# A change to a kernel

A Trainium2 kernel in raw Bass. Each change is traced through the code before it is run; then its result is given, and at the end why.

## The inputs

The reference program's inputs, by name, type and shape:

~~~text
x: float32 [3125, 256]
src: int32 [100000]
dst: int32 [100000]
edge_attr_3: float32 [100000, 3]
edge_attr_4: float32 [100000, 4]
edge_attr_8: float32 [100000, 8]
edge_weight: float32 [100000]
L0_gnn_W6: float32 [256, 256]
L0_gnn_b6: float32 [256]
L0_gnn_W7: float32 [256, 256]
L0_gnn_b7: float32 [256]
L0_gnn_Wp: float32 [256, 256]
L0_gnn_bp: float32 [256]
L1_gnn_w1_s: float32 [64, 64]
L1_gnn_w1_v: float32 [64, 64]
L1_gnn_wsc_s: float32 [64, 64]
L1_gnn_wsc_v: float32 [64, 64]
L1_gnn_w2_s: float32 [128, 64]
L1_gnn_w2_v: float32 [128, 64]
L1_gnn_fc_w1: float32 [8, 64]
L1_gnn_fc_w2: float32 [64, 64]
L1_gnn_fc_w3: float32 [64, 256]
L1_gnn_g_s: float32 [64]
L1_gnn_g_v: float32 [64]
L2_gnn_W: float32 [256, 256]
L2_gnn_a_src: float32 [8, 32]
L2_gnn_a_dst: float32 [8, 32]
L2_gnn_edge_W: float32 [256, 3]
L2_gnn_edge_b: float32 [256]
L2_gnn_bias: float32 [256]
L3_gnn_W: float32 [256, 256]
L3_gnn_b: float32 [256]
~~~

## The kernel

This version passes the check below. Parts that the changes do not touch are left out, as marked.

~~~python
from contextlib import ExitStack
import numpy as np
import concourse.bass as bass
from concourse import mybir
F32, I32, BF16 = mybir.dt.float32, mybir.dt.int32, mybir.dt.bfloat16
ALU, ACT, AX = mybir.AluOpType, mybir.ActivationFunctionType, mybir.AxisListType
def up(n, m):
    return -(-n // m) * m
P = 128
N, E, D = 3125, 100000, 256
NB = -(-N // P)
NPAD = NB * P
LAST = N - (NB - 1) * P
BJ = 16
EJ = up(-(-E // P), BJ)
EF = E - (P - 1) * EJ
PADS = EJ - EF
H, HD = 8, 32
MUL = 64
NCD = up((E + (P - 1) * NB) // P, 8)
GS = 2
NUS = up((E + (GS * P - 1) * NB) // (GS * P), 16)
NCS = NUS * GS
RD, RS = 8, 16
D_IDX, D_DL, D_W, D_EA, D_ONE, D_DST = 0, 1, 2, 3, 6, 7
NO_DST = 4095.0
S_IDX, S_SL, S_SH, S_EA = 0, 1, 2, 6
TW = D + H
BIG = float(2.0 ** 100)
# ... lines 30 to 33 left out
    def n(self, k):
        return self.base + k
# ... lines 36 to 40 left out
    def s(self, c, ring):
        return self.sems[c % ring]
    def n(self, c, ring):
        return self.base[c % ring] + 16 * (c // ring + 1)
# ... lines 45 to 47 left out
class Numbers:
    def __init__(self, eng, regs, row, top):
        self.eng, self.regs, self.row, self.top, self.first = eng, regs, row, top, None
    def at(self, i):
# ... lines 52 to 54 left out
        return self.eng.snap(self.regs[i % 16], min_val=0, max_val=self.top)
def program(nc, t, out):
    with ExitStack() as ctx:
        v, a, pe, g, sp = nc.vector, nc.scalar, nc.tensor, nc.gpsimd, nc.sync
# ... lines 59 to 63 left out
        def again(old, count):
            new = Signal(old.s)
            new.over(old.base + count)
            return new
# ... lines 68 to 73 left out
        ps = [ctx.enter_context(nc.psum_tensor(f"bank{i}", [P, 512], F32))[:, :] for i in range(8)]
        rec_d_dram, rec_s_dram = dram("rec_d", (P * NCD + PADS, RD)), dram("rec_s", (P * NCS + PADS, RS))
        key_dram = dram("key_dram", (EJ, P))
# ... lines 77 to 80 left out
        weights_dram = dram("weights_dram", (NCS, P, D))
        din_dram = dram("din_dram", (NB, P))
        ew_dram = dram("ew_dram", (4, D))
        JD, JS = up(NCD, P) // P, up(NUS, P) // P
        blk_d_dram, blk_s_dram = dram("blk_d_dram", (P, JD), I32), dram("blk_s_dram", (P, JS), I32)
        dl_dram, ea_dram = dram("dl_dram", (NCD, P), BF16), dram("ea_dram", (9, NCD, P), BF16)
        ident, iota = sb("ident", P), sb("iota", P)
        lane = sb("lane", 1)
        rec_d = sb("rec_d_sb", NCD * RD)
        big = sb("big", NCS * RS)
        acc = sb("acc", 2 * NCD * H)
        x = sb("x_res", NB * D)
        norm = sb("norm", max(NCD, NCS))
        idx_s, sl_s = sb("idx_s", NCS, I32), sb("sl_s", NCS)
# ... lines 95 to 110 left out
        def lanes(col, n, k):
            return col.rearrange("p (n o) -> p n o", o=1).to_broadcast([col.shape[0], n, k])
        def rows(row, n, k):
            return row.rearrange("p (o k) -> p o k", o=1).to_broadcast([row.shape[0], n, k])
        def two(name):
            return t[name].rearrange("(k p) n -> p k n", p=P)
        def everywhere(name, n):
            return t[name].rearrange("(o n) -> o n", o=1).to_broadcast([P, n])
        def by_rank(table):
            rows_in = table.shape[0] - PADS
            return table[0:rows_in].rearrange("(p c) r -> p (c r)", p=P)
# ... lines 122 to 142 left out
        NBATCH = EJ // BJ
# ... lines 144 to 151 left out
        ranked_hot, step_done, prefix_kept = (again(blocks_hot, 2 * NBATCH), again(blocks_counted, NBATCH),
                                                signal("prefix_kept"))
        lanes_turned, lanes_hot = signal("lanes_turned"), signal("lanes_hot")
        picks_done, bcast_used = signal("picks_done"), again(blocks_summed, NBATCH)
        rows_ready, fields_staged = signal("rows_ready"), signal("fields_staged")
        bcast_in = slots("bcast_in", 2)
        numbers_ready, numbers_out, numbers_in = signal("numbers_ready"), signal("numbers_out"), signal("numbers_in")
        scattered_s, scattered_d, deg_kept = signal("scattered_s"), signal("scattered_d"), signal("degrees_kept")
# ... lines 160 to 174 left out
        snap = [take((BJ + 1) * NB).rearrange("p (j k) -> p j k", j=BJ + 1) for _ in range(2)]
        hot_b = [h.rearrange("p j k -> p (j k)") for h in hot_hi]
        behind = snap[0][:, 0:BJ, :].rearrange("p j k -> p (j k)")
# ... lines 178 to 188 left out
        cnt_lo = [[r.bitcast(BF16).rearrange("p (j k) -> p j k", j=BJ) for r in half[0:2]]
                  for half in (cnt_first, cnt_second)]
        cnt_w = [[r.bitcast(BF16).rearrange("p (j s k) -> p j s k", j=BJ, s=4) for r in half[2:4]]
                 for half in (cnt_first, cnt_second)]
        stage_s = acc[:, 0:EJ * RS].rearrange("p (j r) -> p j r", r=RS)
        stage_d = x[:, 0:EJ * RD].rearrange("p (j r) -> p j r", r=RD)
        bcast = [cut(ring, k * BJ * P, BJ * P, BJ, P) for k in range(2)]
# ... lines 196 to 213 left out
        HT = BJ // 2
        lane_hot = [[cut(wts, k * HT * P, HT * P, HT, P) for k in range(2)],
                    [r.rearrange("p (j e) -> p j e", j=HT) for r in cnt_first[0:2]]]
        left = wts[:, 0:EJ]
        o = 2 * HT * P
# ... lines 219 to 225 stand in the diff
        o = 2 * P
        nodes, start = small[:, o:o + NB], small[:, o + NB:o + 2 * NB]
        o += 2 * NB
# ... lines 229 to 233 left out
        pad_s, pad_d = sl_s[:, 0:NCS], norm[:, 0:NCD]
        counted = ring[:, 0:JD * NB]
        number_s, number_d = deg_d[:, 0:JS], deg_d[:, JS:JS + JD]
# ... lines 237 to 242 stand in the diff
            g.iota(lane, [[0, 1]], base=0, channel_multiplier=1,
                   allow_small_or_imprecise_dtypes=True).then_inc(made.s, 1)
            g.memset(pad_s, 0.0).then_inc(made.s, 1)
            g.memset(pad_d, 0.0).then_inc(made.s, 1)
            g.wait_ge(made.s, 4)
            g.memset(pad_s.rearrange("p (c r) -> p c r", r=RS)[:, :, S_SL], -1.0).then_inc(made.s, 1)
# ... lines 249 to 255 left out
            for k, (stage, table, landed) in enumerate(((stage_s, rec_s_dram, scattered_s),
                                                        (stage_d, rec_d_dram, scattered_d))):
                g.wait_ge(fields_staged.s, k + 1)
                for j in range(EJ):
                    if k == 0 and j % EH == 0:
                        g.wait_ge(attrs_staged.s, 4 * (j // EH + 1))
                    if j % BJ == 0:
                        g.wait_ge(rows_ready.s, k * NBATCH + j // BJ + 1)
# ... lines 264 to 278 left out
        def prepare_sync():
# ... lines 280 to 286 left out
            sp.dma_start(rec_s_dram[0:P * NCS].rearrange("(p n c) r -> p n (c r)", p=P, n=RS),
                         rows(pad_s, RS, NCS)).then_inc(prefilled.s, 16)
# ... lines 289 to 293 left out
                    load_lanes(buf.rearrange("p j k -> p (j k)"), name, part * EH, EH, attrs_in)
            sp.wait_ge(key_kept.s, 1)
            sp.dma_start(key_dram[0:6 * P].rearrange("(g j) p -> j g p", g=6),
# ... lines 297 to 308 stand in the diff
                sp.dma_start(table, buf).then_inc(numbers_out.s, 16)
                sp.wait_ge(numbers_out.s, 16 * (n + 1))
                sp.dma_start(row[0:1, 0:length], table.rearrange("(o p) j -> o (p j)", o=1)).then_inc(numbers_in.s, 16)
        def prepare_scalar():
# ... lines 313 to 315 left out
            for part in range(QUARTERS):
                js = slice(part * EH, (part + 1) * EH)
                landed += 16 * 3 * (3 if part * EH < EF else 2)
                a.wait_ge(attrs_in.s, landed)
                a.copy(stage_s[:, js, S_SH:S_SH + 4], ea4_raw).then_inc(attrs_staged.s, 1)
                a.copy(stage_s[:, js, S_EA:S_EA + 8], ea8_raw).then_inc(attrs_staged.s, 1)
                a.copy(stage_d[:, js, D_EA:D_EA + 3], ea3_raw).then_inc(attrs_staged.s, 1)
# ... lines 323 to 333 stand in the diff
                pe.matmul(ps[0][:, 0:BJ * NB], ones_b, hot_b[b % 2],
                          start=(b == 0), stop=(b == NBATCH - 1)).then_inc(blocks_counted.s, 1)
        def places_tensor(b):
            pe.wait_ge(blocks_hot.s, NBATCH + b + 1)
            if b >= 2:
                pe.wait_ge(rows_ready.s, b - 1)
# ... lines 340 to 342 left out
        def count_tensor(b):
            for k in range(2):
                pe.wait_ge(counted_hot.s, 2 * b + k + 1)
                for q in range(BJ):
                    ins = pe.matmul(counts[k], cnt_lo[b % 2][k][:, q, :],
                                    cnt_w[b % 2][k][:, q].rearrange("p s k -> p (s k)"),
                                    start=(b == 0 and q == 0), stop=(b == NBATCH - 1 and q == BJ - 1))
# ... lines 350 to 355 left out
        def rank_tensor(b):
            nk = BJ + 1
            pe.wait_ge(ranked_hot.s, ranked_hot.n(b + 1))
# ... lines 359 to 365 stand in the diff
                pe.matmul(bank[:, (q + 1) * NB:nk * NB].rearrange("p (j k) -> p j k", j=BJ - q),
                          hot_lo[b % 2][:, q, :], rows(hot_hi[b % 4][:, q, :], BJ - q, NB),
                          start=False, stop=(q == BJ - 1))
            if b >= 1:
                pe.wait_ge(lanes_hot.s, b)
            for half in range(2):
                for q in range(HT):
                    ins = pe.transpose(hot_bank[half][:, q * P:(q + 1) * P], hot_lo[b % 2][:, half * HT + q, :],
                                       ident_b)
            ins.then_inc(step_done.s, 1)
# ... lines 376 to 384 stand in the diff
            pe.wait_ge(consts.s, 2)
            blocks_tensor()
            pe.wait_ge(keys_ready.s, 1)
            for q in range(7):
                width = min(P, EJ - q * P)
                ins = pe.transpose(key_bank[q // 4][0:width, (q % 4) * P:(q % 4 + 1) * P],
                                   key_f[:, q * P:q * P + width], ident)
            ins.then_inc(key_turned.s, 1)
            for b in range(NBATCH + 2):
                if b < NBATCH:
# ... lines 395 to 397 left out
                if b >= 2:
                    ins = count_tensor(b - 2)
                    if b - 2 in (NBATCH - 3, NBATCH - 1):
                        ins.then_inc(counted_used.s, 1)
            start_tensor()
            pe.wait_ge(rows_ready.s, NBATCH)
            for b in range(NBATCH + 1):
                if b < NBATCH:
# ... lines 406 to 412 stand in the diff
        def blocks_vector(b, pass_i):
            at_b = pass_i * NBATCH + b
            if pass_i == 0:
# ... lines 416 to 421 left out
        def block_starts_vector():
            v.wait_ge(blocks_counted.s, NBATCH)
            drained(v.tensor_reduce(units, ps[0][:, 0:BJ * NB].rearrange("p (k j) -> p k j", k=NB), AX.X, ALU.add))
            unit_starts(GS * P, units, ends_s)
            drained(v.tensor_scalar(base, firsts, float(GS * P), None, ALU.mult))
        def block_places_vector(b):
            js = slice(b * BJ, (b + 1) * BJ)
# ... lines 429 to 435 left out
            table_rows(0, js, b, NCS)
        def count_vector(k, b):
            js, hi = slice(b * BJ, (b + 1) * BJ), hot_hi[2 + k]
            v.tensor_tensor(cnt_lo[b % 2][k], rows(iota_p, BJ, P), lanes(key_lo[k][:, js], BJ, P), ALU.is_equal)
            drained(v.tensor_tensor(hi, rows(iota_p[:, 0:NB], BJ, NB), lanes(key_hi[k][:, js], BJ, NB), ALU.is_equal))
            v.tensor_tensor(cnt_w[b % 2][k], hi.rearrange("p j (o k) -> p j o k", o=1).to_broadcast([P, BJ, 4, NB]),
                            w_part[:, :, js].rearrange("p s (j o) -> p j s o", o=1).to_broadcast([P, BJ, 4, NB]),
# ... lines 443 to 447 left out
        def unit_starts(unit, counted_edges, ends):
            drained(v.tensor_scalar(units_i, counted_edges, float(unit - 1), None, ALU.add))
            drained(v.tensor_scalar(units_i, units_i, unit.bit_length() - 1, None, ALU.logical_shift_right))
            drained(v.tensor_copy(units, units_i))
            drained(v.tensor_tensor_scan(ends, units, zeros.to_broadcast([P, NB]), 0.0, ALU.add, ALU.add))
            drained(v.tensor_tensor(firsts, ends, units, ALU.subtract))
        def start_vector():
# ... lines 455 to 458 left out
            drained(v.tensor_scalar(start, firsts, float(P), None, ALU.mult))
            v.tensor_tensor(start, start, ps[0][:, 4 * NB:5 * NB], ALU.add).then_inc(start_ready.s, 1)
        def rank_vector(b):
            js = slice(b * BJ, (b + 1) * BJ)
            if b >= 2:
                v.wait_ge(step_done.s, step_done.n(b - 1))
# ... lines 465 to 467 left out
            v.wait_ge(bcast_in.s(b, 2), bcast_in.n(b, 2))
            for q in range(BJ):
                at_q = (b % 4) * BJ + q
                ins = v.scalar_tensor_tensor(out=bcast[b % 2][:, q, :], in0=bcast[b % 2][:, q, :],
                                             scalar=key_f[:, b * BJ + q:b * BJ + q + 1], in1=lower_p,
                                             op0=ALU.is_equal, op1=ALU.mult, accum_out=earlier[:, at_q:at_q + 1])
            ins.then_inc(bcast_used.s, 1)
        def rows_vector(b):
# ... lines 476 to 482 stand in the diff
        def table_rows(k, js, b, chunks):
            drained(v.tensor_copy(place_i, place))
            v.tensor_scalar(place_j, place_i, P - 1, None, ALU.bitwise_and)
# ... lines 486 to 489 left out
            if padded < BJ:
                n = BJ - padded
                drained(v.tensor_scalar(place[:, 0:n], iota[:, 0:n], float(P * chunks + b * BJ + padded - EF), pad_lane,
                                       ALU.add, ALU.mult))
                drained(v.tensor_tensor(place_hi[:, padded:BJ], place_hi[:, padded:BJ], place[:, 0:n], ALU.add))
            v.scalar_tensor_tensor(out=row_of[k][:, js], in0=place_lo, scalar=float(chunks), in1=place_hi,
                                   op0=ALU.mult, op1=ALU.add).then_inc(rows_ready.s, 1)
        def bucket_numbers(nb, j, number, ends, out_i):
# ... lines 498 to 500 left out
            return v.tensor_scalar(out_i[:, 0:j], bucket_of[:, 0:j], float(nb - 1), None, ALU.min)
# ... lines 502 to 517 left out
        def prepare_vector():
# ... lines 519 to 528 left out
            v.tensor_scalar(ident, iota, lane[:, 0:1], None, ALU.is_equal)
            v.tensor_scalar(before, iota, lane[:, 0:1], None, ALU.is_gt)
            v.tensor_scalar(at_or_behind, iota, lane[:, 0:1], -1.0, ALU.is_le, ALU.mult)
            v.tensor_scalar(pad_lane, lane, float(P - 1), None, ALU.is_equal)
# ... lines 533 to 538 left out
            for b in range(NBATCH):
# ... lines 540 to 550 left out
            for q in range(7):
                width = min(P, EJ - q * P)
                ins = v.tensor_copy(turned_key[0:width, q * P:(q + 1) * P],
                                    key_bank[q // 4][0:width, (q % 4) * P:(q % 4 + 1) * P])
            ins.then_inc(key_kept.s, 1)
            for b in range(NBATCH + 2):
                if b < NBATCH:
                    blocks_vector(b, 1)
                if 1 <= b <= NBATCH:
# ... lines 560 to 562 left out
                if b == NBATCH + 1:
                    v.wait_ge(counted_used.s, 1)
                if b >= 2:
                    for k in range(2):
                        count_vector(k, b - 2)
            v.wait_ge(counted_used.s, 2)
# ... lines 569 to 579 stand in the diff
            bucket_numbers(NB, JD, number_d, ends_d, block_i).then_inc(numbers_ready.s, 1)
            v.drain()
            v.tensor_copy(deg_d, deg_d_first)
            v.drain().then_inc(deg_kept.s, 1)
        o = 0
        rec_b = cut(acc, o, 3 * P, 3, P)
        o += 3 * P
        rec_t = cut(acc, o, 2 * P, 2, P)
        o += 2 * P
        h1 = cut(acc, o, 2 * 512, 2, 512)
        o += 2 * 512
        h2 = cut(acc, o, 2 * 512, 2, 512)
        o += 2 * 512
        RW = 16
        w_out = cut(acc, o, RW * D, RW, D)
        o += RW * D
        fc1 = cut(acc, o, 512, 4, P)
        o += 512
        fc2, fc3 = acc[:, o:o + P], acc[:, o + P:o + P + D]
# ... lines 599 to 602 left out
        fc_zeroed, fc_in, fc_scaled = signal("fc_zeroed"), signal("fc_in"), signal("fc_scaled")
        rec_b_in, w_stored = slots("rec_b_in", 3), slots("w_stored", 2)
        rec_turned, rec_kept = signal("rec_turned"), signal("rec_kept")
        first_done, first_act = signal("first_done"), signal("first_act")
        second_done, second_act = signal("second_done"), signal("second_act")
# ... lines 608 to 614 stand in the diff
            v.wait_ge(fc_in.s, 16 * 18)
# ... lines 616 to 624 stand in the diff
                sp.dma_start(fc1[k * RS + S_EA:k * RS + S_EA + 8, k // 2, (k % 2) * MUL:(k % 2) * MUL + MUL],
                             t["L1_gnn_fc_w1"]).then_inc(fc_in.s, 16)
            for k in range(2):
                sp.dma_start(fc2[k * MUL:(k + 1) * MUL, k * MUL:(k + 1) * MUL],
                             t["L1_gnn_fc_w2"]).then_inc(fc_in.s, 16)
# ... lines 630 to 738 stand in the diff
        v.wait_ge(numbers_in.s, 32)
        meet()
# ... lines 741 to 777 left out
        def linear_tensor(view, weight, width=D):
            for n in range(NB + 2):
                if n < NB:
                    if n >= 4:
                        pe.wait_ge(col_kept.s, col_kept.n(n - 3))
                    for k in range(2):
                        ins = pe.transpose(ps[n % 4][:, k * P:(k + 1) * P], view[:, n, k * P:(k + 1) * P], ident)
# ... lines 785 to 794 left out
        def linear_keep(b):
# ... lines 796 to 798 left out
            a.copy(turned[:, b % 4, :], ps[b % 4][:, 0:D]).then_inc(col_kept.s, 1)
# ... lines 800 to 827 left out
        NT = up(NCD, P) // P
# ... lines 829 to 836 left out
        def rows_tensor():
            pe.wait_ge(rec_in.s, 16)
            for f, where in enumerate(row_fields):
                for g_i in range(NT):
                    c0 = last_chunk(g_i)
                    ins = pe.transpose(ps[2 * f + g_i // 4][:, g_i % 4 * P:(g_i % 4 + 1) * P],
                                       recd3[:, c0:c0 + P, where], ident)
                ins.then_inc(rows_turned.s, 1)
        def rows_vector_parts():
            for f in range(4):
# ... lines 847 to 851 left out
                for lo, hi, bank in halves:
                    ins = v.tensor_copy(part[:, 0, lo:hi], bank[:, 0:hi - lo])
                then_v(ins)
                if f < 3:
                    for lo, hi, bank in halves:
                        ins = v.tensor_tensor(row_left[:, lo:hi], bank[:, 0:hi - lo], part[:, 0, lo:hi], ALU.subtract)
# ... lines 858 to 873 left out
        def first_sync():
# ... lines 875 to 880 left out
            sp.dma_start(rec_d, by_rank(rec_d_dram)).then_inc(rec_in.s, 16)
# ... lines 882 to 950 left out
        def first_scalar():
            for n in range(NCD + 12):
# ... lines 953 to 959 left out
                if c >= 0:
# ... lines 961 to 966 left out
                    ins = a.mul(onehot[:, c % 16, :], dst_hot[c // 8 % 4][:, c % 8, :], norm[:, c:c + 1])
# ... lines 968 to 1047 left out
        recs3 = cut(big, 0, NCS * RS, NCS, RS)
# ... lines 1049 to 1052 left out
        def second_sync():
            sp.wait_ge(table_out.s, table_out.n(0))
            sp.dma_start(big[:, 0:NCS * RS], by_rank(rec_s_dram)).then_inc(rec_in.s, 16)
# ... lines 1056 to 1122 left out
        def y_scalar():
            for b in range(NB):
# ... lines 1125 to 1127 left out
                a.copy(turned1[0:MUL, b % 2, :], ps[b % 2][0:MUL, :]).then_inc(col_kept.s, 1)
# ... lines 1129 to 1167 left out
        def third_sync():
# ... lines 1169 to 1175 left out
            for c in range(NCS):
                if c >= W1:
                    sp.wait_ge(mixed.s, c - W1 + 1)
                sp.dma_start(w_rows[:, c % W1, :], weights_dram[c]).then_inc(w_rows_in.s(c, W1), 16)
# ... lines 1180 to 1199 left out
        def third_scalar():
            a.wait_ge(keys_kept.s, 1)
            for n in range(NCS + 7):
# ... lines 1203 to 1213 left out
                if 0 <= c < NCS:
# ... lines 1215 to 1218 left out
                    if c % 4 == 3:
                        then_a(ins)
                        a.activation(hot, hot, ACT.Relu, bias=1.0, scale=-1.0).then_inc(hot_made.s, 1)
# ... lines 1222 to 1301 left out
        def output_scalar():
            root_scalar(dn)
            for n in range(NB + 2):
                if n < NB:
# ... lines 1306 to 1309 left out
                    a.copy(turned_x[0:MUL, n % 2, :], ps[4 * (n % 2) + 1][0:MUL, :]).then_inc(col_kept.s, 1)
# ... lines 1311 to 1394 left out
        def attention_tensor():
            pe.wait_ge(weights_in.s, weights_in.n(0))
            for ki in range(2):
                for ko in range(2):
                    ins = pe.transpose(ps[4 + ki][:, ko * P:(ko + 1) * P], w_att[:, ko, ki * P:(ki + 1) * P], ident)
# ... lines 1400 to 1408 left out
            for k, flag in enumerate((flag0, flag1)):
                for half in range(2):
                    ins = pe.matmul(ps[2 * k + half][:, 0:CH], flag, dst[:, half * CH:(half + 1) * CH],
                                    start=True, stop=True)
            ins.then_inc(ends_spread.s, 1)
        def attention_scalar():
            for n in range(NB + 3):
# ... lines 1416 to 1418 left out
                if b >= 0:
                    a.wait_ge(col_product.s, col_product.n(b + 1))
                    a.copy(source[:, b, :], ps[4 + b % 4][:, 0:TW])
                    a.copy(heads[:, b, 0, :], ps[4 + b % 4][:, H:LW2]).then_inc(source_kept.s, 1)
            a.drain().then_inc(table_ready.s, 1)
            a.wait_ge(ends_spread.s, ends_spread.n(1))
            for k, buf in enumerate((first_bc, last_bc)):
                for half in range(2):
                    a.copy(buf[:, half * CH:(half + 1) * CH], ps[2 * k + half][:, 0:CH]).then_inc(ends_kept.s, 1)
        def attention_vector():
# ... lines 1429 to 1431 left out
            then_v(v.tensor_scalar(last_lane, lane, float(P - 1), None, ALU.is_equal))
# ... lines 1433 to 1449 left out
            for b in range(NB):
# ... lines 1451 to 1454 left out
                if b % 5 == 4:
                    five, left5 = slice(b - 4, b + 1), piece_left[:, (b - 4) % 10:(b - 4) % 10 + 5, :]
# ... lines 1457 to 1461 left out
            for j in range(3):
                rows_j = slice(j * 32, j * 32 + 32)
# ... lines 1464 to 1469 left out
        def attention_constants_vector():
            v.tensor_reduce(ones_row, ident[:, 9:9 + 3 * 32].rearrange("p (j k) -> p j k", j=3)[:, :, 0], AX.X, ALU.add)
# ... lines 1472 to 1493 left out
            then_v(v.tensor_reduce(hmask, ident.rearrange("p (c h) -> p h c", h=H), AX.X, ALU.add))
            v.tensor_reduce(cmask, ident.rearrange("p (c h) -> p c h", h=H), AX.X, ALU.add)
# ... lines 1496 to 1521 left out
        hots_made, heads_done, enc_done = again(mixed, NCS), again(dotted, NCS), again(reduced, NCS)
        made_heads, added_logits = again(scaled_y, NCS), again(mids_v, NUS)
        logits_kept, logits_turned, turns_made = again(rec_turned, NG), again(rec_kept, NG), again(first_done, NG)
        turns_kept, maxed, max_turned = again(first_act, NG), again(second_done, NG), again(second_act, NG)
        picked_ends, max_kept = again(third_done, NCS), again(w_kept, NCS)
        nodes_spread, enc_kept = again(rows_ready, 2 * NBATCH), again(hot_made, 0)
# ... lines 1528 to 1536 left out
        def logits_sync():
            for n in range(-16, NCD):
                if n % 16 == 0:
                    i = n // 16 + 1
                    if i < NBT:
# ... lines 1542 to 1544 left out
                        sp.dma_start(hot_n[:, i % 3, 0:nc_i * P], dl_dram[16 * i:16 * i + nc_i]
                                     .rearrange("(o c) e -> o (c e)", o=1).to_broadcast([P, nc_i * P])
# ... lines 1547 to 1567 left out
        def logits_tensor():
            blk = Numbers(pe, regs_t, blk_d_row, NB - 1)
            pe.wait_ge(consts_made.s, consts_made.n(1))
            for n in range(NCD + 24):
# ... lines 1572 to 1597 left out
                for i in range(NBT):
                    end = min(16 * i + 15, NCD - 1)
                    parts = in_batch(i) * H
                    if n == end + 4:
# ... lines 1602 to 1604 left out
                        pe.transpose(ps[5][0:parts, 0:P], alpha[:, 16 * i:16 * i + parts // H, :]
                                     .rearrange("p c h -> p (c h)"), ident).then_inc(logits_turned.s, 1)
                    if n == end + 12:
# ... lines 1608 to 1610 left out
                        pe.transpose(ps[7][:, 0:parts], both[0:parts, i % 2, :], ident[0:parts, 0:parts])
# ... lines 1612 to 1614 left out
        def logits_scalar():
            a.wait_ge(consts_made.s, consts_made.n(1))
            for n in range(NCD + 16):
# ... lines 1618 to 1623 left out
                for i in range(NBT):
# ... lines 1625 to 1627 left out
                    if n == 16 * i:
                        if i >= 1:
                            a.wait_ge(turns_made.s, turns_made.n(i))
                        a.copy(node_of[:, 0:parts].rearrange("p (c h) -> p c h", h=H),
                               lanes(dst[:, 16 * i:16 * i + chunks], chunks, H)).then_inc(nodes_spread.s, 1)
                    if n == min(16 * i + 6, NCD + 1):
# ... lines 1634 to 1636 left out
                        a.copy(turns[0:parts, i % 2, 0:P], ps[6][0:parts, 0:P]).then_inc(turns_kept.s, 1)
                    if n == end + 11:
# ... lines 1639 to 1641 left out
                        a.mul(picks[0:parts, 0, :], cmask[0:parts, :], both[0:parts, i % 2, 0:1])
                        a.mul(picks[0:parts, 1, :], cmask[0:parts, :], both[0:parts, i % 2, P - 1:P]
                              ).then_inc(picked_ends.s, 1)
                    if n == end + 15:
                        a.wait_ge(max_turned.s, max_turned.n(i + 1))
                        a.copy(amax[:, 16 * i:16 * i + chunks, :].rearrange("p c h -> p (c h)"), ps[7][:, 0:parts])
                        a.copy(bwd[:, 16 * i:16 * i + chunks], ps[7][0:H, P:P + chunks])
                        a.copy(fwd[:, 16 * i:16 * i + chunks], ps[7][0:H, P + 16:P + 16 + chunks]
# ... lines 1650 to 1721 left out
        o = 8 * TW + OH3 * 512
        ident_b3 = ring[:, o:o + P // 2].bitcast(BF16)
        assert o + P // 2 <= ring.shape[1]
        accs_zeroed, carried, carry_spread = again(lanes_turned, 0), again(lanes_hot, NBATCH), again(picks_done, 0)
        carry_used, lowered = again(counted_used, 2), again(counted_hot, 2 * NBATCH)
        aways_made = again(mids_g, NUS)
        exps, msgs_v = again(step_done, NBATCH + 1), again(prefix_kept, NBATCH)
        def sums_sync():
            for c in range(NCD):
                if c >= RB:
                    sp.wait_ge(msgs_v.s, msgs_v.n(c - RB + 1))
                sp.dma_start(hs[:, c % RB, :], rows_spill[c]).then_inc(spill.s(c, RB), 16)
        def weighted_rows(eng, c):
            eng.wait_ge(exps.s, exps.n(c // 4 + 1))
# ... lines 1736 to 1744 left out
        def sums_scalar():
            a.copy(ident_b3, ident)
            a.copy(away_b[:, 0, :], off_first).then_inc(aways_made.s, 1)
            for n in range(NCD + 6):
                if n < NCD and n % 4 == 0:
# ... lines 1750 to 1752 left out
                    for k in range(4):
                        ins = a.activation(hot[:, k, :], iota, ACT.Abs, bias=recd3[:, n + k, D_DL:D_DL + 1], scale=-1.0)
                    then_a(ins)
                    a.activation(hot, hot, ACT.Relu, bias=1.0, scale=-1.0).then_inc(hot_made.s, 1)
                c = n - 6
                if c >= 0 and c % 4 == 3:
# ... lines 1759 to 1762 left out
                    a.activation(msg[:, 4 * (i % 2):4 * (i % 2) + 4, D:TW], alpha[:, 4 * i:4 * i + 4, :],
                                 ACT.Exp).then_inc(exps.s, 1)
        def away_tensor(k):
            cs = slice(k // (2 * H) * CH, (k // (2 * H) + 1) * CH)
            pe.matmul(ps[k % 8][:, 0:CH], ident_b3, away_b[:, k % 2, cs], start=True, stop=False)
        def sums_tensor():
# ... lines 1769 to 1772 left out
            for k in range(4 * H):
                half, h, reach = k // (2 * H), k // 2 % H, (fwd, bwd)[k % 2]
# ... lines 1775 to 1777 left out
                pe.matmul(ps[k % 8][:, 0:CH], lanes(ident[0:H, h:h + 1], 1, P)[:, 0, :],
                          reach[:, half * CH:(half + 1) * CH], start=False, stop=True).then_inc(carry_spread.s, 1)
            pe.wait_ge(carry_used.s, carry_used.n(4 * H))
            pe.wait_ge(accs_zeroed.s, accs_zeroed.n(1))
            for c in range(NCD):
                pe.wait_ge(hot_made.s, hot_made.n(c // 4 + 1))
                pe.wait_ge(msgs_v.s, msgs_v.n(c + 1))
# ... lines 1785 to 1788 left out
        def carry_vector():
# ... lines 1790 to 1797 left out
            for half in range(2):
                cs = slice(half * CH, (half + 1) * CH)
# ... lines 1800 to 1807 left out
        def sums_vector():
            blk = Numbers(v, regs_v, blk_d_row, NB - 1)
            v.wait_ge(accs_zeroed.s, accs_zeroed.n(1))
            for n in range(NCD + 4):
                c = n
                if c < NCD:
                    weighted_rows(v, c).then_inc(msgs_v.s, 1)
# ... lines 1815 to 1865 left out
        def fourth_vector():
            blk = Numbers(v, regs_v, blk_s_row, NB - 1)
            for n in range(NCS + 16):
                if n < NCS:
# ... lines 1870 to 1881 left out
        def fourth_tensor():
            for c in range(NCS):
# ... lines 1884 to 1920 left out
        gather_pool(sg, scaled_table, lambda c: idx_s[:, c:c + 1], NCS, R4)
# ... lines 1922 to 1935 left out
def kernel(**inputs):
# ... lines 1937 to 1940 left out
    for name in _INS:
        arr = np.ascontiguousarray(inputs[name])
# ... lines 1943 to 1948 left out
~~~

## The check

Each version is built for the chip and then run in the instruction-level simulator with its race detector on. The run must end, and the outputs must be finite and agree with the reference within bounds. A version can fail by a data race, a semaphore race, a deadlock, NaN or inf, wrong values, a read of memory that it has not written, or a refusal by the build. The simulator fills memory that was never written with NaN and refuses most reads of bytes that still belong to an earlier tile.

## Change 1, to the kernel above

~~~diff
--- before.py
+++ after.py
@@ -219,7 +219,7 @@
         ident_b, ones_b, at_or_behind = (wts[:, o + k * P // 2:o + (k + 1) * P // 2].bitcast(BF16) for k in range(3))
         base = wts[:, o + 3 * P // 2:o + 3 * P // 2 + NB]
         hot_bank = [ps[bank].bitcast(BF16) for bank in (1, 7)]
-        key_bank, pick_bank = [ps[1], ps[6]], [ps[4], ps[6]]
+        key_bank, pick_bank = [ps[1], ps[6]], ps[4]
         iota_p, lower_p = ps[5][:, 0:P], ps[5][:, P:2 * P]
         counts = [ps[6][:, 0:4 * NB], ps[0][:, 0:4 * NB]]
         ones, before = small[:, 0:P], small[:, P:2 * P]
@@ -237,6 +237,13 @@
         bucket_of, bucket_i = ring[:, 1000:1000 + JD], ring[:, 1100:1100 + JD].bitcast(I32)
         block_i = ring[:, 1200:1200 + JD].bitcast(I32)
         DIN = 9600
+        NG = NCS // 8
+        FIRST = 12
+        STEPS = up(8 * NG + 14, NBATCH - FIRST) // (NBATCH - FIRST)
+        third_bank = [ps[0][:, 0:D], ps[6][:, 0:D]]
+        hidden_bank, turn_bank = ps[3], ps[3][:, 0:P]
+        def mlp_steps(b):
+            return range(max(0, (b - FIRST) * STEPS), max(0, min(8 * NG + 14, (b - FIRST + 1) * STEPS)))
         def prepare_pool():
             g.iota(iota, [[1, P]], base=0, channel_multiplier=0,
                    allow_small_or_imprecise_dtypes=True).then_inc(made.s, 1)
@@ -297,12 +304,21 @@
                          turned_key[:, 0:6 * P].rearrange("j (g p) -> j g p", g=6)).then_inc(key_out.s, 16)
             sp.dma_start(key_dram[6 * P:EJ], turned_key[0:EJ - 6 * P, 6 * P:7 * P]).then_inc(key_out.s, 16)
             sp.wait_ge(key_out.s, 32)
-            for b in range(NBATCH):
-                if b >= 2:
-                    sp.wait_ge(bcast_used.s, bcast_used.n(b - 1))
-                sp.dma_start(bcast[b % 2].rearrange("p j e -> p (j e)"),
-                             key_dram[b * BJ:(b + 1) * BJ].rearrange("(o j) p -> o (j p)", o=1)
-                             .to_broadcast([P, BJ * P])).then_inc(bcast_in.s(b, 2), 16)
+            for b in range(-1, NBATCH + 1):
+                if b + 1 < NBATCH:
+                    if b >= 1:
+                        sp.wait_ge(bcast_used.s, bcast_used.n(b))
+                    sp.dma_start(bcast[(b + 1) % 2].rearrange("p j e -> p (j e)"),
+                                 key_dram[(b + 1) * BJ:(b + 2) * BJ].rearrange("(o j) p -> o (j p)", o=1)
+                                 .to_broadcast([P, BJ * P])).then_inc(bcast_in.s(b + 1, 2), 16)
+                if b == FIRST:
+                    fc_sync()
+                for n in range(3, NG + 3):
+                    if 8 * n - 2 in mlp_steps(b):
+                        mlp_sync(n)
+            for n in range(3, NG + 3):
+                if 8 * n - 2 >= 8 * NG + 14:
+                    mlp_sync(n)
             kept = ((bucket_i[:, 0:JS], blk_s_dram, blk_s_row, P * JS), (block_i, blk_d_dram, blk_d_row, P * JD))
             for n, (buf, table, row, length) in enumerate(kept):
                 sp.wait_ge(numbers_ready.s, n + 1)
@@ -323,11 +339,15 @@
                 a.copy(stage_d[:, js, D_W], w_raw[:, js]).then_inc(attrs_staged.s, 1)
             for b in range(NBATCH):
                 a.wait_ge(step_done.s, step_done.n(b + 1))
-                a.copy(snap[b % 2].rearrange("p j k -> p (j k)"), ps[2 + b % 2][:, 0:(BJ + 1) * NB]
+                a.copy(snap[b % 2].rearrange("p j k -> p (j k)"), ps[2][:, 0:(BJ + 1) * NB]
                        ).then_inc(prefix_kept.s, 1)
                 for half in range(2):
                     ins = a.copy(lane_hot[b % 2][half].rearrange("p j e -> p (j e)"), hot_bank[half])
                 ins.then_inc(lanes_hot.s, 1)
+                for n in mlp_steps(b):
+                    mlp_scalar(n)
+            for n in mlp_steps(NBATCH):
+                mlp_scalar(n)
         def blocks_tensor():
             for b in range(NBATCH):
                 pe.wait_ge(blocks_hot.s, b + 1)
@@ -359,7 +379,7 @@
             if b >= 1:
                 pe.wait_ge(prefix_kept.s, b)
             carry = start if b == 0 else snap[(b - 1) % 2][:, BJ, :]
-            bank = ps[2 + b % 2]
+            bank = ps[2]
             pe.matmul(bank[:, 0:nk * NB].rearrange("p (j k) -> p j k", j=nk), ident, rows(carry, nk, NB),
                       start=True, stop=False)
             for q in range(BJ):
@@ -376,9 +396,9 @@
         def pick_tensor(b):
             pe.wait_ge(prefix_kept.s, b + 1)
             pe.wait_ge(lanes_hot.s, b + 1)
-            pe.wait_ge(rows_ready.s, NBATCH + max(0, b - 1))
+            pe.wait_ge(rows_ready.s, NBATCH + b)
             for q in range(BJ):
-                ins = pe.matmul(pick_bank[b % 2][:, q * NB:(q + 1) * NB], lane_hot[b % 2][q // HT][:, q % HT, :],
+                ins = pe.matmul(pick_bank[:, q * NB:(q + 1) * NB], lane_hot[b % 2][q // HT][:, q % HT, :],
                                 snap[b % 2][:, q, :], start=True, stop=True)
             return ins
         def prepare_tensor():
@@ -406,7 +426,12 @@
                     rank_tensor(b)
                 if b >= 1:
                     ins = pick_tensor(b - 1)
-            ins.then_inc(step_done.s, 1)
+                if b == NBATCH:
+                    ins.then_inc(step_done.s, 1)
+                if b == FIRST:
+                    pe.wait_ge(fc_scaled.s, 1)
+                for n in mlp_steps(b):
+                    mlp_tensor(n)
         def field(out_f, key, shift, mask):
             drained(v.tensor_scalar(tmp_i, key, shift, mask, ALU.logical_shift_right, ALU.bitwise_and))
             drained(v.tensor_copy(out_f, tmp_i))
@@ -476,7 +501,7 @@
             v.drain()
             v.wait_ge(step_done.s, step_done.n(min(b + 3, NBATCH + 1)))
             drained(v.tensor_tensor(picked_rows, hot_hi[b % 4],
-                                   pick_bank[b % 2][:, 0:BJ * NB].rearrange("p (j k) -> p j k", j=BJ), ALU.mult))
+                                   pick_bank[:, 0:BJ * NB].rearrange("p (j k) -> p j k", j=BJ), ALU.mult))
             drained(v.tensor_reduce(place, picked_rows, AX.X, ALU.add))
             drained(v.tensor_tensor(place, place, earlier[:, (b % 4) * BJ:(b % 4 + 1) * BJ], ALU.add))
             table_rows(1, slice(b * BJ, (b + 1) * BJ), b, NCD)
@@ -569,11 +594,13 @@
             degrees_vector(0, deg_s)
             degrees_vector(1, deg_d_first)
             start_vector()
-            for b in range(NBATCH + 3):
+            for b in range(NBATCH + 2):
                 if b < NBATCH:
                     rank_vector(b)
-                if b >= 3:
-                    rows_vector(b - 3)
+                if b == FIRST:
+                    mlp_vector()
+                if b >= 2:
+                    rows_vector(b - 2)
             v.wait_ge(number_made.s, 2)
             bucket_numbers(NB, JS, number_s, ends_s, bucket_i).then_inc(numbers_ready.s, 1)
             v.drain()
@@ -608,7 +635,6 @@
         third_done, w_kept = signal("third_done"), signal("w_kept")
         din_turned, din_ready = signal("din_turned"), signal("din_ready")
         din_out, din_in = signal("din_out"), signal("din_in")
-        NG = NCS // 8
         def mlp_vector():
             v.wait_ge(scattered_s.s, 16 * EJ)
             v.memset(fc_all, 0.0).then_inc(fc_zeroed.s, 1)
@@ -616,9 +642,10 @@
             then_v(v.tensor_scalar(fc3, fc3, 0.125, None, ALU.mult))
             v.tensor_scalar(fc3[:, 2 * MUL:3 * MUL], fc3[:, 2 * MUL:3 * MUL], 0.5773502691896258, None,
                             ALU.mult).then_inc(fc_scaled.s, 1)
+        def degrees_out_vector():
             v.wait_ge(din_turned.s, 1)
             v.tensor_copy(din_t, ps[4][0:NB, 0:P]).then_inc(din_ready.s, 1)
-        def mlp_sync():
+        def fc_sync():
             sp.wait_ge(scattered_s.s, 16 * EJ)
             sp.wait_ge(fc_zeroed.s, 1)
             for k in range(8):
@@ -630,109 +657,101 @@
                 for to, part in enumerate((0, 2, 3, 1)):
                     sp.dma_start(fc3[k * MUL:(k + 1) * MUL, to * MUL:(to + 1) * MUL],
                                  t["L1_gnn_fc_w3"][:, part * MUL:(part + 1) * MUL]).then_inc(fc_in.s, 16)
-            for n in range(NG + 2):
-                if n < NG:
-                    if n >= 3:
-                        sp.wait_ge(rec_turned.s, n - 2)
-                        sp.wait_ge(w_kept.s, 8 * (n - 2))
-                    sp.dma_start(rec_b[:, n % 3, :], by_rank(rec_s_dram)[:, n * P:(n + 1) * P]
-                                 ).then_inc(rec_b_in.s(n, 3), 16)
-                i = n - 2
-                if i >= 0:
-                    sp.wait_ge(w_kept.s, 8 * (i + 1))
-                    sp.dma_start(weights_dram[8 * i:8 * i + 8].rearrange("c p k -> p c k"),
-                                 w_out[:, 8 * (i % 2):8 * (i % 2) + 8, :]).then_inc(w_stored.s(i, 2), 16)
+            for n in range(3):
+                rec_b_sync(n)
+        def rec_b_sync(n):
+            sp.dma_start(rec_b[:, n % 3, :], by_rank(rec_s_dram)[:, n * P:(n + 1) * P]
+                         ).then_inc(rec_b_in.s(n, 3), 16)
+        def mlp_sync(n):
+            i = n - 3
+            sp.wait_ge(w_kept.s, 8 * (i + 1))
+            sp.dma_start(weights_dram[8 * i:8 * i + 8].rearrange("c p k -> p c k"),
+                         w_out[:, 8 * (i % 2):8 * (i % 2) + 8, :]).then_inc(w_stored.s(i, 2), 16)
+            if n < NG:
+                sp.wait_ge(rec_turned.s, n - 2)
+                rec_b_sync(n)
+        def degrees_sync():
             sp.wait_ge(din_ready.s, 1)
             sp.dma_start(din_dram, din_t).then_inc(din_out.s, 16)
             sp.wait_ge(din_out.s, 16)
             sp.dma_start(din_row, din_dram.rearrange("(o b) p -> o (b p)", o=1).to_broadcast([P, NPAD])
                          ).then_inc(din_in.s, 16)
-        def mlp_tensor():
+        def mlp_tensor(n):
+            c = n - 5
+            if c >= 0 and c % 8 == 0 and c // 8 < NG:
+                i = c // 8
+                pe.wait_ge(rec_b_in.s(i, 3), rec_b_in.n(i, 3))
+                if i >= 1:
+                    pe.wait_ge(second_act.s, i)
+                pe.transpose(turn_bank, rec_b[:, i % 3, :], ident).then_inc(rec_turned.s, 1)
+            c = n - 7
+            if c >= 0 and c % 8 == 0 and c // 8 < NG:
+                i = c // 8
+                pe.wait_ge(rec_kept.s, i + 1)
+                for j in range(4):
+                    ins = pe.matmul(hidden_bank[:, j * P:(j + 1) * P], fc1[:, j, :], rec_t[:, i % 2, :],
+                                    start=True, stop=True)
+                ins.then_inc(first_done.s, 1)
+            c = n - 10
+            if c >= 0 and c % 8 == 0 and c // 8 < NG:
+                i = c // 8
+                pe.wait_ge(first_act.s, i + 1)
+                pe.matmul(hidden_bank, fc2, h1[:, i % 2, :], start=True, stop=True).then_inc(second_done.s, 1)
+            c = n - 14
+            if 0 <= c < NCS:
+                i, k = c // 8, c % 8
+                half = slice((k % 2) * MUL, (k % 2) * MUL + MUL)
+                if k == 0:
+                    pe.wait_ge(second_act.s, i + 1)
+                if c >= 2:
+                    pe.wait_ge(w_kept.s, c - 1)
+                pe.matmul(third_bank[c % 2], h2[half, i % 2, (k // 2) * P:(k // 2) * P + P],
+                          fc3[half, :], start=True, stop=True).then_inc(third_done.s, 1)
+        def degrees_tensor():
             pe.wait_ge(deg_kept.s, 1)
-            pe.wait_ge(fc_scaled.s, 1)
-            for n in range(8 * NG + 14):
-                i = n // 8
-                c = n - 5
-                if c >= 0 and c % 8 == 0 and c // 8 < NG:
-                    i = c // 8
-                    pe.wait_ge(rec_b_in.s(i, 3), rec_b_in.n(i, 3))
-                    if i >= 1:
-                        pe.wait_ge(rec_kept.s, i)
-                    pe.transpose(ps[0][:, 0:P], rec_b[:, i % 3, :], ident).then_inc(rec_turned.s, 1)
-                c = n - 7
-                if c >= 0 and c % 8 == 0 and c // 8 < NG:
-                    i = c // 8
-                    pe.wait_ge(rec_kept.s, i + 1)
-                    if i >= 1:
-                        pe.wait_ge(first_act.s, i)
-                    for j in range(4):
-                        ins = pe.matmul(ps[1][:, j * P:(j + 1) * P], fc1[:, j, :], rec_t[:, i % 2, :],
-                                        start=True, stop=True)
-                    ins.then_inc(first_done.s, 1)
-                c = n - 10
-                if c >= 0 and c % 8 == 0 and c // 8 < NG:
-                    i = c // 8
-                    pe.wait_ge(first_act.s, i + 1)
-                    if i >= 1:
-                        pe.wait_ge(second_act.s, i)
-                    pe.matmul(ps[4], fc2, h1[:, i % 2, :], start=True, stop=True).then_inc(second_done.s, 1)
-                c = n - 14
-                if 0 <= c < NCS:
-                    i, k = c // 8, c % 8
-                    half = slice((k % 2) * MUL, (k % 2) * MUL + MUL)
-                    if k == 0:
-                        pe.wait_ge(second_act.s, i + 1)
-                    if c >= 3:
-                        pe.wait_ge(w_kept.s, c - 2)
-                    pe.matmul(ps[5 + c % 3][:, 0:D], h2[half, i % 2, (k // 2) * P:(k // 2) * P + P],
-                              fc3[half, :], start=True, stop=True).then_inc(third_done.s, 1)
-            pe.wait_ge(deg_kept.s, 1)
-            pe.wait_ge(second_act.s, NG)
             pe.transpose(ps[4][0:NB, 0:P], deg_d[:, 0:NB], ident).then_inc(din_turned.s, 1)
-        def mlp_scalar():
-            for n in range(8 * NG + 14):
-                c = n - 5
-                if c >= 0 and c % 8 == 0 and c // 8 < NG:
-                    i = c // 8
-                    a.wait_ge(rec_turned.s, i + 1)
+        def mlp_scalar(n):
+            c = n - 5
+            if c >= 0 and c % 8 == 0 and c // 8 < NG:
+                i = c // 8
+                a.wait_ge(rec_turned.s, i + 1)
+                if i >= 2:
+                    a.wait_ge(first_done.s, i - 1)
+                a.copy(rec_t[:, i % 2, :], turn_bank).then_inc(rec_kept.s, 1)
+            c = n - 7
+            if c >= 0 and c % 8 == 0 and c // 8 < NG:
+                i = c // 8
+                a.wait_ge(first_done.s, i + 1)
+                if i >= 2:
+                    a.wait_ge(second_done.s, i - 1)
+                a.activation(h1[:, i % 2, :], hidden_bank, ACT.Silu, scale=float(1.0 / np.sqrt(8.0))
+                             ).then_inc(first_act.s, 1)
+            c = n - 10
+            if c >= 0 and c % 8 == 0 and c // 8 < NG:
+                i = c // 8
+                a.wait_ge(second_done.s, i + 1)
+                if i >= 2:
+                    a.wait_ge(third_done.s, 8 * (i - 1))
+                a.activation(h2[:, i % 2, :], hidden_bank, ACT.Silu, scale=0.125).then_inc(second_act.s, 1)
+            c = n - 14
+            if 0 <= c < NCS:
+                i, k = c // 8, c % 8
+                a.wait_ge(third_done.s, c + 1)
+                if k == 0:
+                    a.wait_ge(rec_b_in.s(i, 3), rec_b_in.n(i, 3))
                     if i >= 2:
-                        a.wait_ge(first_done.s, i - 1)
-                    a.copy(rec_t[:, i % 2, :], ps[0][:, 0:P]).then_inc(rec_kept.s, 1)
-                c = n - 7
-                if c >= 0 and c % 8 == 0 and c // 8 < NG:
-                    i = c // 8
-                    a.wait_ge(first_done.s, i + 1)
-                    if i >= 2:
-                        a.wait_ge(second_done.s, i - 1)
-                    a.activation(h1[:, i % 2, :], ps[1], ACT.Silu, scale=float(1.0 / np.sqrt(8.0))
-                                 ).then_inc(first_act.s, 1)
-                c = n - 10
-                if c >= 0 and c % 8 == 0 and c // 8 < NG:
-                    i = c // 8
-                    a.wait_ge(second_done.s, i + 1)
-                    if i >= 2:
-                        a.wait_ge(third_done.s, 8 * (i - 1))
-                    a.activation(h2[:, i % 2, :], ps[4], ACT.Silu, scale=0.125).then_inc(second_act.s, 1)
-                c = n - 14
-                if 0 <= c < NCS:
-                    i, k = c // 8, c % 8
-                    a.wait_ge(third_done.s, c + 1)
-                    if k == 0:
-                        a.wait_ge(rec_b_in.s(i, 3), rec_b_in.n(i, 3))
-                        if i >= 2:
-                            a.wait_ge(w_stored.s(i, 2), w_stored.n(i, 2) - 16)
-                    a.mul(w_out[:, c % RW, 0:2 * MUL], ps[5 + c % 3][:, 0:2 * MUL],
-                          rec_b[:, i % 3, k * RS + S_SH:k * RS + S_SH + 1])
-                    a.copy(w_out[:, c % RW, 2 * MUL:D], ps[5 + c % 3][:, 2 * MUL:D]).then_inc(w_kept.s, 1)
+                        a.wait_ge(w_stored.s(i, 2), w_stored.n(i, 2) - 16)
+                a.mul(w_out[:, c % RW, 0:2 * MUL], third_bank[c % 2][:, 0:2 * MUL],
+                      rec_b[:, i % 3, k * RS + S_SH:k * RS + S_SH + 1])
+                a.copy(w_out[:, c % RW, 2 * MUL:D], third_bank[c % 2][:, 2 * MUL:D]).then_inc(w_kept.s, 1)
         prepare_pool()
         prepare_sync()
         prepare_scalar()
         prepare_tensor()
         prepare_vector()
-        mlp_vector()
-        mlp_sync()
-        mlp_tensor()
-        mlp_scalar()
+        degrees_out_vector()
+        degrees_sync()
+        degrees_tensor()
         v.wait_ge(w_stored.s(NG - 2, 2), w_stored.n(NG - 2, 2))
         v.wait_ge(w_stored.s(NG - 1, 2), w_stored.n(NG - 1, 2))
         v.wait_ge(scattered_d.s, 16 * EJ)
~~~

### Trace

1. The hunks, in order.
 - `pick_bank` becomes the single bank `ps[4]`.
 - New constants: `NG`, `FIRST`, `STEPS`; `third_bank` is ps[0]/ps[6], `hidden_bank` and `turn_bank` are ps[3]; `mlp_steps(b)` is added.
 - SP loop: `bcast` prefetched one batch ahead, with `fc_sync` and `mlp_sync` interleaved.
 - ACT loop: the prefix copy reads ps[2] only; `mlp_scalar` steps added.
 - `rank_tensor`: bank ps[2] only.
 - `pick_tensor`: waits `rows_ready` at `NBATCH + b` instead of `NBATCH + max(0, b - 1)`.
 - `prepare_tensor`: the last `step_done` increment moves inside the loop at `b == NBATCH`; MLP steps added.
 - `rows_vector`: reads the single pick bank.
 - `prepare_vector`: `rows_vector(b - 2)` replaces `rows_vector(b - 3)`; `mlp_vector()` runs at `b == FIRST`.
 - MLP functions become per-step; the degree work is split off.

2. Constants. EJ = up(782, 16) = 784, so NBATCH = 49. NB = 25. NUS = up(415, 16) = 416, NCS = 832, NG = 104, and 8*NG + 14 = 846. STEPS = ceil(846/37) = 23. `mlp_steps(12)` is 0..22, `mlp_steps(13)` is 23..45, `mlp_steps(48)` is 828..845, and `mlp_steps(49)` is range(851, 846), empty. All 846 steps run once.

3. The prefix bank. Does `rank_tensor(b)` overwrite ps[2] before ACT has copied batch b-1? `pe.wait_ge(prefix_kept.s, b)` stands before the matmul, and ACT's copy of b-1 makes the b-th increment. Closed.

4. The pick bank, write after read. `pick_tensor(b)` overwrites ps[4], which `rows_vector(b-1)` reads. Its wait is now `NBATCH + b`. The counter `rows_ready` gets 49 increments from the k = 0 pass, then one from `table_rows(1, ...)` at the end of each `rows_vector`. So `NBATCH + b` means `rows_vector(0)` to `rows_vector(b-1)` are done. The bank is safe against overwrite. Whether that wait can always be met is checked in steps 8 and 9.

5. The entry at b = 12. Vector runs `rank_vector(12)`, then `mlp_vector`: it waits for `scattered_s`, zeroes, signals `fc_zeroed`, and waits for `fc_in` at 16*18. SP's `fc_sync` sends 8 fc1 copies, 2 fc2 and 8 fc3, which is 18. `rank_vector(12)` needs `bcast_in` for batch 12, issued by SP at b = 11, before `fc_sync`. The k = 0 scatter on the Pool queue needs only `rows_ready` up to 49, already made. No cycle here.

6. SP's MLP steps. `mlp_sync(3)` is placed at step 22, in b = 12, and waits for `w_kept` at 8; c = 7 is step 21, also in b = 12. In general `8*(n-2)` chunks end at step 8n - 3, one before 8n - 2. The load of group n precedes its transpose at step 8n + 5. The last store, n = 106, has 8n - 2 = 846 and runs after the loop. SP in iteration b may block on ACT's work of batch b, but `bcast` for b was issued in iteration b-1. The `w_out` reuse at c = 8i (step 8i + 14) needs the store of group i-2, queued at step 8i + 6. Closed.

7. MLP banks. On ps[3] the transpose of group i waits `second_act` at i, the first matmul waits `rec_kept` at i + 1, and the second matmul waits `first_act` at i + 1, so each write follows the last read. On ps[0]/ps[6], chunk c waits `w_kept` at c - 1, meaning chunk c-2 was read. `counts` on those banks is finished before ranking: `degrees_vector` and `start_vector` precede the rank loop on Vector, and PE reaches the MLP only after `fc_scaled`. Closed.

8. The pick/rows handshake, by hand. `rows_vector(b)` runs `v.drain()` and then `v.wait_ge(step_done.s, step_done.n(min(b + 3, NBATCH + 1)))`. `rank_tensor(b)` makes increment b + 1.
 - First trip: `rows_vector(0)` waits for 3, made by `rank_tensor(2)`, which follows `pick_tensor(0)` on PE. `pick_tensor(1)` runs after `rank_tensor(2)` in PE iteration 2 and waits for `rows_ready` 50, made by `rows_vector(0)`. Vector does `rank_vector(2)` before `rows_vector(0)`, so `rank_tensor(2)` has its inputs. No cycle.
 - Middle: at b = 12, `rows_vector(10)` waits for 13, made by `rank_tensor(12)`. `pick_tensor(11)` afterwards waits for 60, which `rows_vector(10)` makes. No cycle.
 - Late: at PE iteration 48, `rank_tensor(48)` makes increment 49. `rows_vector(46)` waits for min(49, 50) = 49. `pick_tensor(47)` then waits for 96 and gets it from `rows_vector(46)`. No cycle.

9. The last trip. At PE iteration 49 there is no `rank_tensor`. `pick_tensor(48)` waits for `rows_ready` at 49 + 48 = 97, made by `rows_vector(47)`. `rows_vector(47)` waits for `step_done` at min(50, 50) = 50. The rank calls supply only 49 increments, and the 50th is `if b == NBATCH: ins.then_inc(step_done.s, 1)`, carried by the last matmul of `pick_tensor(48)` itself. Can another increment reach 50? `exps` is `again(step_done, NBATCH + 1)`, which fixes the total at 50, so no. Can another reach 97? `nodes_spread` is `again(rows_ready, 2 * NBATCH)`, so 98 in all, of which the 97th and 98th belong to `rows_vector(47)` and `rows_vector(48)`. PE waits for Vector and Vector waits for PE.

10. Could the order on Vector help? `rows_vector(47)` is called at loop trip 49 and `rows_vector(48)` at trip 50, in program order on one queue. In the old code `pick_tensor(48)` waited for only 49 + 47 = 96, made by `rows_vector(46)`, whose wait was 49. The two-bank form therefore had one batch of slack that the single bank removes at the end.

11. Remaining places. `degrees_tensor` writes ps[4] after `deg_kept`, which follows every `rows_vector` on Vector; it would be ordered. `acc` from column 0 to 7680 holds MLP buffers over `stage_s`; the `scattered_s` wait covers the Pool reads, and SP's record loads and weight copies follow `fc_sync`. No earlier race appears in the printed lines. The contents of `take` are left out and are not relied on.

12. Weighing. Steps 3 to 7 close, and the run proceeds through batch 48 with the MLP interleaved. The fault of step 9 is met on every schedule: `pick_tensor(48)` and `rows_vector(47)` wait for each other. Nothing printed fails before it. The forecast is a deadlock.

Verdict before the run: it deadlocks (chance of passing: 3 in 100).

### Result

The version deadlocked.

~~~text
DeadlockException: Deadlock detected!
simulate(): machine quiescent with 41 timeline(s) still parked — deadlock:
  Core 0: DVE is stuck at I-20463 (TensorTensor, kernel.py:503): blocks_counted (Sem117) is 98 and must be >= 99. ACT I-132291 (Activ
~~~

## Trying a fix

Step 9 found this fault. `step_done` starts `blocks_counted` at base 49, so the message's 98 is its 49th increment and 99 its 50th. DVE's parked TensorTensor is the multiply in `rows_vector(47)`. The rest of the message, from ACT onward, is cut.

~~~diff
--- before.py
+++ after.py
@@ -427,5 +427,5 @@
                 if b >= 1:
                     ins = pick_tensor(b - 1)
-                if b == NBATCH:
+                if b >= NBATCH - 1:
                     ins.then_inc(step_done.s, 1)
                 if b == FIRST:
@@ -500,5 +500,5 @@
         def rows_vector(b):
             v.drain()
-            v.wait_ge(step_done.s, step_done.n(min(b + 3, NBATCH + 1)))
+            v.wait_ge(step_done.s, step_done.n(b + 3))
             drained(v.tensor_tensor(picked_rows, hot_hi[b % 4],
                                    pick_bank[:, 0:BJ * NB].rearrange("p (j k) -> p j k", j=BJ), ALU.mult))
@@ -1745,5 +1745,5 @@
         carry_used, lowered = again(counted_used, 2), again(counted_hot, 2 * NBATCH)
         aways_made = again(mids_g, NUS)
-        exps, msgs_v = again(step_done, NBATCH + 1), again(prefix_kept, NBATCH)
+        exps, msgs_v = again(step_done, NBATCH + 2), again(prefix_kept, NBATCH)
         def sums_sync():
             for c in range(NCD):
~~~

`pick_tensor(47)` now makes increment 50 and `pick_tensor(48)` makes 51, so `rows_vector(47)` can finish and supply `rows_ready` 97. `rows_vector(48)` waits for 51. The total becomes 51, hence the new base of `exps`. PE's queue order keeps the increments ordered. The risk is a race or an overlap, possibly in left-out buffers, between the interleaved MLP and later work that the deadlock hid. A pass is likely. Chance of passing: 80 in 100.

The patched version passed the check.

The pass confirms that the cycle was the fault and that no second one lay behind it in this check; the patched version was not run on a chip. The patch cures the fault. It lets `rows_vector(47)` wait on `pick_tensor(47)`, whose result it reads, instead of on `pick_tensor(48)`, so the change's single banks and its interleaving stay. The three hunks were run together, so none is proven alone.

## Why change 1 failed

The rule is the code's own arithmetic: a wait can be met only if its count is reached by increments that do not themselves depend on that wait. Before the change two pick banks protected these lines: `pick_tensor(48)` waited for 49 + 47 = 96, made by `rows_vector(46)`, which needed only 49. A chip would hang as well: the Trainium skill's page on debugging hangs names unsatisfiable semaphore waits as a cause (not run).

The trace in hindsight. The forecast was right, by the real cause. Steps 8 to 10 decided it, and they hold. The "only" of step 5 is wrong: the scatter also has the printed waits on `fields_staged` and `attrs_staged`, which make no cycle there. Step 11 places the weight copies and record loads after `fc_sync`; the weight copies and the first three record loads stand in it, behind its waits on `scattered_s` and `fc_zeroed`, so they are ordered all the same. Recounted: NBATCH 49, 846 MLP steps at 23 a batch (18 in batch 48), 18 weight copies, 7680 columns of `acc`, and the handshake counts of step 8. The pass of the patched version settles by simulation the doubts closed in steps 3 to 7 and 11 for this interleaving; it settles nothing about the chip. Step 11 set aside the left-out `take` lines and did not rest on them.

To carry over. When a wait moves to a later count, as here where a double-buffered bank becomes single, run the first and last trips by hand: a clamped count such as `min(b + 3, NBATCH + 1)` may then be met only by an instruction that waits on the waiter.
